# Prologue attention of the first token tile: evacuation of the transposed probabilities, its semaphores, the tensor-engine order, and the timing of the context-column load

A Trainium2 kernel in raw Bass, reviewed for correctness before it was run.

## The reference

~~~python
import numpy as np
import jax
import jax.numpy as jnp
def _softmax(x, axis=-1):
    return jax.nn.softmax(x, axis=axis)
def _gelu(x):
    return jax.nn.gelu(x, approximate=True)
def _silu(x):
    return jax.nn.silu(x)
def _sigmoid(x):
    return jax.nn.sigmoid(x)
def _layernorm(x, axis=-1, eps=1e-05):
    m = jnp.mean(x, axis=axis, keepdims=True)
    v = jnp.var(x, axis=axis, keepdims=True)
    return (x - m) / jnp.sqrt(v + eps)
def _scatter_add(tgt, idx, src, axis=0):
    return tgt.at[idx].add(src)
def _segment_sum(src, seg, n):
    return jax.ops.segment_sum(src, seg, n)
kernel_name = 'mk_xattn_ffn_d1_seqx_r4_77f853'
def setup_inputs(seed: int=0):
    np.random.seed(seed)
    _w = jnp.asarray
    def _rec_inputs():
        import jax
        import jax.numpy as jnp
        _rk = jax.random.key(seed)
        x = 7.22e-05 + 1 * jax.random.normal(jax.random.fold_in(_rk, 1), (8, 256, 256), jnp.float32)
        _lenS = 256 - jax.random.randint(jax.random.fold_in(_rk, 7), (8,), 0, max(1, 256 // 4) + 1, jnp.int32)
        _lenS2 = 256 - jax.random.randint(jax.random.fold_in(_rk, 8), (8,), 0, max(1, 256 // 4) + 1, jnp.int32)
        _ctx_1024P = jax.random.normal(jax.random.fold_in(_rk, 11), (8, 16, 256), jnp.float32)
        _ctx_1024c = jax.random.dirichlet(jax.random.fold_in(_rk, 511), 0.3 * jnp.ones((16,), jnp.float32), (8, 256))
        _ctx_1024t = jnp.einsum('bsk,bkd->bsd', _ctx_1024c, _ctx_1024P)
        _ctx_1024t = _ctx_1024t * jax.lax.rsqrt(jnp.mean(jnp.square(_ctx_1024t)) + 1e-12) * 0.953939
        ctx_1024 = 4.13588e-05 + 0.999923 * (_ctx_1024t + 0.3 * jax.random.normal(jax.random.fold_in(_rk, 611), (8, 256, 256), jnp.float32))
        _validS = jnp.arange(256)[None, :] < _lenS[:, None]
        _validS2 = jnp.arange(256)[None, :] < _lenS2[:, None]
        _causal = jnp.tril(jnp.ones((256, 256), dtype=bool))
        mask_BxS2_ik1 = jnp.where(jnp.broadcast_to(_validS2[:, :], (8, 256)), 1, 0).astype(jnp.int32)
        return (x, ctx_1024, mask_BxS2_ik1)
    x, ctx_1024, mask_BxS2_ik1 = _rec_inputs()
    def _L0_xattn_setup():
        import jax, jax.numpy as jnp
        import numpy as np
        import math
        B, T, EMB = (4, 512, 256)
        PAD_TAIL = 64
        key = jax.random.key(seed)
        kq, kk, kv = jax.random.split(key, 3)
        query = jax.random.normal(kq, (B, T, EMB), dtype=jnp.float32)
        k = jax.random.normal(kk, (B, T, EMB), dtype=jnp.float32)
        value = jax.random.normal(kv, (B, T, EMB), dtype=jnp.float32)
        attention_mask = jnp.concatenate([jnp.ones((B, T - PAD_TAIL), dtype=jnp.int32), jnp.zeros((B, PAD_TAIL), dtype=jnp.int32)], axis=1)
        return {'query': query, 'key': k, 'value': value, 'attention_mask': attention_mask}
    _L0_xattn_all = _L0_xattn_setup()
    _L0_xattn_in = {k: v for k, v in _L0_xattn_all.items() if k in ()}
    del _L0_xattn_all
    def _L0_ffn_setup():
        import jax, jax.numpy as jnp
        import numpy as np
        D_IN, D_HID = (256, 1024)
        def _ternary(key, shape):
            return jax.random.randint(key, shape, -1, 2).astype(jnp.float32)
        def _tlin(x, w, s):
            return jnp.einsum('bsi,oi->bso', x, w) * s
        key = jax.random.key(seed)
        ks = jax.random.split(key, 12)
        inv = lambda fan: 1.0 / np.sqrt(fan).astype(np.float32)
        return {'x': jax.random.normal(ks[0], (4, 512, D_IN), dtype=jnp.float32), 'w1_w': _ternary(ks[1], (D_HID, D_IN)), 'w1_s': jax.random.uniform(ks[2], (D_HID,), dtype=jnp.float32) * inv(D_IN), 'w2_w': _ternary(ks[3], (D_HID, D_IN)), 'w2_s': jax.random.uniform(ks[4], (D_HID,), dtype=jnp.float32) * inv(D_IN), 'h1_w': _ternary(ks[5], (D_HID, D_HID)), 'h1_s': jax.random.uniform(ks[6], (D_HID,), dtype=jnp.float32) * inv(D_HID), 'h2_w': _ternary(ks[7], (D_HID, D_HID)), 'h2_s': jax.random.uniform(ks[8], (D_HID,), dtype=jnp.float32) * inv(D_HID), 'w3_w': _ternary(ks[9], (D_IN, D_HID)), 'w3_s': jax.random.uniform(ks[10], (D_IN,), dtype=jnp.float32) * inv(D_HID)}
    _L0_ffn_all = _L0_ffn_setup()
    _L0_ffn_in = {k: v for k, v in _L0_ffn_all.items() if k in ('w1_w', 'w1_s', 'w2_w', 'w2_s', 'h1_w', 'h1_s', 'h2_w', 'h2_s', 'w3_w', 'w3_s')}
    del _L0_ffn_all
    return {'x': x, 'ctx_1024': ctx_1024, 'mask_BxS2_ik1': mask_BxS2_ik1, 'L0_ffn_w1_w': _L0_ffn_in['w1_w'], 'L0_ffn_w1_s': _L0_ffn_in['w1_s'], 'L0_ffn_w2_w': _L0_ffn_in['w2_w'], 'L0_ffn_w2_s': _L0_ffn_in['w2_s'], 'L0_ffn_h1_w': _L0_ffn_in['h1_w'], 'L0_ffn_h1_s': _L0_ffn_in['h1_s'], 'L0_ffn_h2_w': _L0_ffn_in['h2_w'], 'L0_ffn_h2_s': _L0_ffn_in['h2_s'], 'L0_ffn_w3_w': _L0_ffn_in['w3_w'], 'L0_ffn_w3_s': _L0_ffn_in['w3_s']}
def reference(x, ctx_1024, mask_BxS2_ik1, L0_ffn_w1_w, L0_ffn_w1_s, L0_ffn_w2_w, L0_ffn_w2_s, L0_ffn_h1_w, L0_ffn_h1_s, L0_ffn_h2_w, L0_ffn_h2_s, L0_ffn_w3_w, L0_ffn_w3_s):
    import jax
    import jax.numpy as jnp
    def _L0_xattn_ref(query, key, value, attention_mask):
        import jax, jax.numpy as jnp
        import numpy as np
        import math
        B, T, EMB = (4, 512, 256)
        PAD_TAIL = 64
        Bq, Tq, emb = query.shape
        Tk = key.shape[1]
        scale = 1.0 / math.sqrt(emb)
        scores = jnp.einsum('bqd,bkd->bqk', query, key) * scale
        neg_inf = jnp.float32(-jnp.inf)
        if Tq == Tk:
            causal = jnp.triu(jnp.ones((Tq, Tk), dtype=bool), k=1)
            scores = jnp.where(causal[None, :, :], neg_inf, scores)
        key_pad = (attention_mask == 0)[:, None, :]
        scores = jnp.where(key_pad, neg_inf, scores)
        attn = jax.nn.softmax(scores, axis=-1)
        out = jnp.einsum('bqk,bkd->bqd', attn, value)
        return out
    def _L0_ffn_ref(x, w1_w, w1_s, w2_w, w2_s, h1_w, h1_s, h2_w, h2_s, w3_w, w3_s):
        import jax, jax.numpy as jnp
        import numpy as np
        D_IN, D_HID = (256, 1024)
        def _ternary(key, shape):
            return jax.random.randint(key, shape, -1, 2).astype(jnp.float32)
        def _tlin(x, w, s):
            return jnp.einsum('bsi,oi->bso', x, w) * s
        h = jax.nn.silu(_tlin(x, w1_w, w1_s)) * _tlin(x, w2_w, w2_s)
        h = jax.nn.gelu(_tlin(h, h1_w, h1_s), approximate=False)
        h = jax.nn.gelu(_tlin(h, h2_w, h2_s), approximate=False)
        return _tlin(h, w3_w, w3_s)
    x = x + _L0_xattn_ref(_layernorm(x, axis=-1), ctx_1024, ctx_1024, mask_BxS2_ik1)
    x = x + _L0_ffn_ref(_layernorm(x, axis=-1), L0_ffn_w1_w, L0_ffn_w1_s, L0_ffn_w2_w, L0_ffn_w2_s, L0_ffn_h1_w, L0_ffn_h1_s, L0_ffn_h2_w, L0_ffn_h2_s, L0_ffn_w3_w, L0_ffn_w3_s)
    return x
_drawn_inputs = setup_inputs
def setup_inputs(seed=0):
    import zlib
    import numpy as np
    out = dict(_drawn_inputs(seed))
    spreads = {}
    factors = {}
    for name, (base, spread) in spreads.items():
        noise = np.random.default_rng([zlib.crc32(name.encode()), seed]).standard_normal(out[name].shape)
        drawn = base * np.exp(spread * noise) if base else spread * noise
        out[name] = jnp.asarray(drawn.astype(out[name].dtype))
    for name, factor in factors.items():
        out[name] = (out[name] * factor).astype(out[name].dtype)
    return out
~~~

## The kernel before

This version passed the check below.

~~~python
from contextlib import ExitStack
import concourse.bass as bass
from concourse import mybir
F32 = mybir.dt.float32
F32R = mybir.dt.float32r
BF16 = mybir.dt.bfloat16
I32 = mybir.dt.int32
U16 = mybir.dt.uint16
ALU = mybir.AluOpType
ACT = mybir.ActivationFunctionType
RADD = bass.bass_isa.ReduceOp.add
P = 128
BATCH, SEQ, EMB, HID = 8, 256, 256, 1024
PAIR = 2
TOK = PAIR * SEQ
TILES = BATCH // PAIR
ROWS = TOK // P
EC = EMB // P
HC = HID // P
KEYS = P + SEQ
EPS = 1e-5
SCALE = float(EMB) ** -0.5
MASKED = -1.5e38
FLOOR = -1.0e37
PIECE = 1024
GU_P = 2 * EC * HID // PIECE
H_P = HC * HID // PIECE
DOWN_P = HC * EMB // PIECE
PIECES = GU_P + 2 * H_P + DOWN_P
GATE_UP_A, GATE_UP_B, HID1A, HID1B, HID2A, HID2B, HID2C, DOWN = range(8)
HID1_CHUNKS = {HID1A: (0, 4), HID1B: (4, 8)}
HID2_CHUNKS = {HID2A: (0, 3), HID2B: (3, 5), HID2C: (5, 8)}
SPANS = {GATE_UP_A: (0, GU_P // 2), GATE_UP_B: (GU_P // 2, GU_P), DOWN: (PIECES - DOWN_P, PIECES)}
SPANS.update({seg: (GU_P + a, GU_P + b) for seg, (a, b) in HID1_CHUNKS.items()})
SPANS.update({seg: (GU_P + H_P + a, GU_P + H_P + b) for seg, (a, b) in HID2_CHUNKS.items()})
WARM = (10, 0, 2, 1, 9, 3, 1)
RING = 6
CH = 3 * HC
def xattn_ffn(nc, x, ctx_rows_d, ctx_cols_d, mask_d, weights_d, scales_d, down_scale_d, out):
    staged_d = nc.dram_tensor("weights_staged", [PIECES, P, PIECE], F32).ap()
    x_v = x.rearrange("(t r p) d -> t p r d", p=P, r=ROWS)
    ctx_v = ctx_rows_d.rearrange("(t r p) d -> t p r d", p=P, r=ROWS)
    out_v = out.rearrange("(t r p) d -> t p r d", p=P, r=ROWS)
    stack = ExitStack()
    with stack:
        def sb(name, shape, dt=F32):
            return stack.enter_context(nc.sbuf_tensor(name, shape, dt))
        def sem(name):
            return stack.enter_context(nc.semaphore(name))
        weights = sb("weights", [P, PIECES, PIECE], F32R)
        h_hi = [sb(f"h_hi{n}", [P, HC, TOK], F32R) for n in range(2)]
        h_lo = [sb(f"h_lo{n}", [P, HC, TOK], F32R) for n in range(2)]
        xn_hi = sb("xn_hi", [P, EC, TOK], F32R)
        xn_lo = sb("xn_lo", [P, EC, TOK], F32R)
        x_in = sb("x_in", [P, ROWS, EMB])
        x_attn = sb("x_attn", [P, ROWS, EMB])
        residual = sb("residual", [P, ROWS, EMB])
        ctx_rows = sb("ctx_rows", [P, ROWS, EMB])
        ctx_cols = sb("ctx_cols", [P, EC, TOK])
        mask = sb("mask", [P, PAIR, KEYS])
        work = sb("work", [P, ROWS * EMB])
        turned = sb("turned", [P, EC * TOK])
        gate = sb("gate", [P, 2, TOK])
        act32 = sb("act32", [P, 3, TOK])
        down_scale = sb("down_scale", [P, EMB])
        scales = sb("scales", [P, 4, HC])
        ident = sb("ident", [P, P])
        tri = sb("tri", [P, P])
        scaled = sb("scaled", [P, 2, EMB])
        low_sums = sb("low_sums", [P, PIECES])
        seg_flags = sb("seg_flags", [P, len(SPANS)])
        stats = sb("stats", [P, ROWS, 6])
        mean_var = sb("mean_var", [P, ROWS, 2])
        var_eps = sb("var_eps", [P, ROWS])
        rstd = sb("rstd", [P, ROWS])
        minus_half = sb("minus_half", [P, ROWS])
        row_max = sb("row_max", [P, ROWS])
        neg_max = sb("neg_max", [P, ROWS])
        row_sum = sb("row_sum", [P, ROWS])
        warm_in = sb("warm_in", [P, 1])
        warm = sb("warm", [P, 2])
        inv_sum = sb("inv_sum", [P, ROWS])
        xn = work[:].rearrange("p (r d) -> p r d", r=ROWS)
        probs = work[:, 0:PAIR * KEYS].rearrange("p (b k) -> p b k", b=PAIR)
        q_cols = turned[:].rearrange("p (b c t) -> p b c t", b=PAIR, c=EC)
        test_out = scaled[:].rearrange("p n d -> p (n d)").bitcast(BF16)
        probs_t = turned[:, 0:PAIR * KEYS].rearrange("p (b k) -> p b k", b=PAIR)
        gate_scale, up_scale, h1_scale, h2_scale = (scales[:, n] for n in range(4))
        att = [stack.enter_context(nc.psum_tensor(f"att{n}", [P, 512], F32)) for n in range(2)]
        ring = [stack.enter_context(nc.psum_tensor(f"ring{n}", [P, 512], F32)) for n in range(RING)]
        staged = [sem(f"staged{n}") for n in range(PIECES)]
        loaded = [sem(f"loaded{n}") for n in range(PIECES)]
        scales_in = sem("scales_in")
        down_scale_in = sem("down_scale_in")
        x_loaded = [sem(f"x_loaded{b}") for b in range(PAIR)]
        ctx_cols_in = sem("ctx_cols_in")
        ctx_rows_in = sem("ctx_rows_in")
        mask_loaded = sem("mask_loaded")
        out_stored = sem("out_stored")
        ident_made = sem("ident_made")
        idle_made = sem("idle_made")
        tri_made = sem("tri_made")
        pool_step = sem("pool_step")
        rstd_ready = sem("rstd_ready")
        flag_ready = sem("flag_ready")
        low_summed = sem("low_summed")
        q_evacuated = sem("q_evacuated")
        probs_ready = sem("probs_ready")
        xn_hi_ready = sem("xn_hi_ready")
        residual_set = sem("residual_set")
        gate_done = sem("gate_done")
        hi_done = sem("hi_done")
        gelu_done = sem("gelu_done")
        stats_step = sem("stats_step")
        moments = sem("moments")
        xn_ready = sem("xn_ready")
        maxed = sem("maxed")
        mask_step = sem("mask_step")
        mask_made = sem("mask_made")
        neg_ready = sem("neg_ready")
        inv_ready = sem("inv_ready")
        probs_evac = sem("probs_evac")
        x_attn_done = sem("x_attn_done")
        xn_split = sem("xn_split")
        gated = sem("gated")
        hi_made = sem("hi_made")
        split = sem("split")
        down_free = sem("down_free")
        result_done = sem("result_done")
        q_turned = sem("q_turned")
        scores_done = sem("scores_done")
        probs_turned = sem("probs_turned")
        attended = sem("attended")
        xn_turned = sem("xn_turned")
        gate_mm = sem("gate_mm")
        up_mm = sem("up_mm")
        hid_mm = sem("hid_mm")
        down_mm = sem("down_mm")
        def half(b, q):
            return (b, slice(0, P)) if q == 0 else (b, slice(P, KEYS))
        block = stack.enter_context(nc.Block())
        @block.sync
        def _(sp):
            def load_queries(t):
                for b in range(PAIR):
                    rows = slice(2 * b, 2 * b + 2)
                    sp.dma_start(x_in[:, rows], x_v[t][:, rows]).then_inc(x_loaded[b], 16)
                sp.dma_start(ctx_cols[:], ctx_cols_d[t]).then_inc(ctx_cols_in, 16)
            def load_mask(t):
                sp.dma_start(mask[:].bitcast(I32), mask_d[t].partition_broadcast(P)).then_inc(mask_loaded, 16)
            def load_values(t):
                sp.dma_start(ctx_rows[:], ctx_v[t]).then_inc(ctx_rows_in, 16)
            def load_next(t):
                sp.wait_ge(x_attn_done, ROWS * t)
                load_queries(t)
                load_mask(t)
                load_values(t)
            def stage(n):
                sp.dma_start(staged_d[n], weights_d[n]).then_inc(staged[n], 16)
            def load_piece(n):
                sp.wait_ge(staged[n], 16)
                sp.dma_start(weights[:, n].bitcast(F32), staged_d[n]).then_inc(loaded[n], 16)
            def store(t):
                for r in range(ROWS):
                    sp.wait_ge(result_done, ROWS * t + r + 1)
                    sp.dma_start(out_v[t][:, r], residual[:, r]).then_inc(out_stored, 16)
            load_queries(0)
            load_mask(0)
            stage(0)
            stage(1)
            load_values(0)
            load_piece(0)
            sp.dma_start(scales[:], scales_d).then_inc(scales_in, 16)
            load_piece(1)
            ahead = 2
            for n in range(2, 2 + ahead):
                stage(n)
            for n in range(2, PIECES):
                load_piece(n)
                if n + ahead < PIECES:
                    stage(n + ahead)
                if n == SPANS[HID1A][0]:
                    sp.dma_start(down_scale[:], down_scale_d.partition_broadcast(P)).then_inc(down_scale_in, 16)
                if n == SPANS[HID1A][1] - 1:
                    sp.wait_ge(x_attn_done, ROWS)
                    load_queries(1)
                if n == SPANS[HID1B][1] - 1:
                    load_mask(1)
                    load_values(1)
            with sp.Fori(0, TILES - 2) as t:
                load_next(t + 2)
                store(t)
            for t in range(TILES - 2, TILES):
                store(t)
            sp.wait_ge(out_stored, 16 * ROWS * TILES)
        @block.gpsimd
        def _(pool):
            steps = [0]
            def chain(ins):
                ins.then_inc(pool_step, 1)
                steps[0] += 1
                pool.wait_ge(pool_step, steps[0])
            chain(nc.gpsimd.memset(ident[:], 0.0))
            nc.gpsimd.affine_select(out=ident[:], in_=ident[:], compare_op=ALU.not_equal, fill=1.0, base=0,
                                    pattern=[[-1, P]], channel_multiplier=1).then_inc(ident_made, 1)
            nc.gpsimd.memset(minus_half[:], -0.5).then_inc(ident_made, 1)
            chain(nc.gpsimd.memset(tri[:], 0.0))
            nc.gpsimd.affine_select(out=tri[:], in_=tri[:], compare_op=ALU.is_ge, fill=MASKED, base=0,
                                    pattern=[[-1, P]], channel_multiplier=1).then_inc(tri_made, 1)
            pool.wait_ge(ident_made, 2)
            def make_rstd(t, norm, rows=range(ROWS)):
                pool.wait_ge(moments, ROWS * (2 * t + norm) + rows[-1] + 1)
                cols = slice(rows[0], rows[-1] + 1)
                chain(nc.gpsimd.tensor_scalar(var_eps[:, cols], mean_var[:, cols, 1], 1.0, EPS, ALU.mult, ALU.add))
                nc.gpsimd.tensor_tensor(rstd[:, cols], var_eps[:, cols], minus_half[:, cols], op=ALU.pow
                                        ).then_inc(rstd_ready, len(rows))
            def combine_flag(seg):
                first, end = SPANS[seg]
                pool.wait_ge(low_summed, end)
                while end - first > 1:
                    h = (end - first) // 2
                    chain(nc.gpsimd.tensor_tensor(low_sums[:, first:first + h], low_sums[:, first:first + h],
                                                  low_sums[:, end - h:end], op=ALU.add))
                    end -= h
                nc.gpsimd.partition_all_reduce(seg_flags[:, seg:seg + 1], low_sums[:, first:first + 1], P, RADD
                                               ).then_inc(flag_ready, 1)
            for norm in range(2):
                for b in range(PAIR):
                    make_rstd(0, norm, range(2 * b, 2 * b + 2))
                if norm == 0:
                    combine_flag(GATE_UP_A)
            combine_flag(GATE_UP_B)
            combine_flag(HID1A)
            make_rstd(1, 0)
            for seg in (HID1B, HID2A, HID2B, HID2C):
                combine_flag(seg)
            make_rstd(1, 1)
            combine_flag(DOWN)
            for t in range(2, TILES):
                make_rstd(t, 0)
                make_rstd(t, 1)
        @block.scalar
        def _(act):
            def test_piece(n):
                act.wait_ge(loaded[n], 16)
                if n:
                    act.wait_ge(low_summed, n)
                low = weights[:, n].bitcast(U16)[:, 0:2 * PIECE:2]
                nc.scalar.activation(test_out, low, ACT.Copy, accum_out=low_sums[:, n:n + 1]
                                     ).then_inc(low_summed, 1)
            def evacuate_q(t):
                for b in range(PAIR):
                    act.wait_ge(q_turned, PAIR * t + b + 1)
                    nc.scalar.activation(turned[:, b * 512:(b + 1) * 512], att[b][:], ACT.Copy, scale=SCALE
                                         ).then_inc(q_evacuated, 1)
            def exponentials(t):
                for n in range(ROWS):
                    b, cols = half(n // 2, n % 2)
                    if n % 2 == 0:
                        act.wait_ge(neg_ready, PAIR * t + b + 1)
                    nc.scalar.activation(probs[:, b, cols], probs[:, b, cols], ACT.Exp, bias=neg_max[:, n:n + 1],
                                         accum_out=row_sum[:, n:n + 1]).then_inc(probs_ready, 1)
            def split_xn(t):
                for b in range(PAIR):
                    act.wait_ge(xn_turned, PAIR * t + b + 1)
                    nc.scalar.activation(xn_hi[:, :, b * SEQ:(b + 1) * SEQ],
                                         att[b][:].rearrange("p (c t) -> p c t", c=EC), ACT.Copy
                                         ).then_inc(xn_hi_ready, 1)
            def set_residual(t):
                act.wait_ge(x_attn_done, ROWS * (t + 1))
                if not isinstance(t, int) or t > 0:
                    act.wait_ge(out_stored, 16 * ROWS * t)
                nc.scalar.activation(residual[:], x_attn[:], ACT.Copy).then_inc(residual_set, 1)
            def hi_part(t, c):
                act.wait_ge(gated, HC * t + c + 1)
                nc.scalar.activation(h_hi[0][:, c], act32[:, c % 3], ACT.Copy).then_inc(hi_done, 1)
            def first_layer(t, tests=()):
                for c in range(HC + 1):
                    if c < HC:
                        act.wait_ge(gate_mm, HC * t + c + 1)
                        if c >= 2 or not isinstance(t, int) or t > 0:
                            act.wait_ge(gated, HC * t + c - 1)
                        nc.scalar.activation(gate[:, c % 2], ring[2 * c % RING][:], ACT.Silu,
                                             scale=gate_scale[:, c:c + 1]).then_inc(gate_done, 1)
                    if c >= 1:
                        hi_part(t, c - 1)
                    if c % 2 == 0 and tests:
                        test_piece(tests.pop(0))
            def gelu(t, layer, c):
                n = HC * (layer + 1) + c
                scale = (h1_scale, h2_scale)[layer]
                act.wait_ge(hid_mm, 2 * HC * t + HC * layer + c + 1)
                act.wait_ge(split, CH * t + n - 2)
                nc.scalar.activation(act32[:, n % 3], ring[(2 * HC + HC * layer + c) % RING][:], ACT.Gelu,
                                     scale=scale[:, c:c + 1]).then_inc(gelu_done, 1)
            def tile(t, tests=None, more=True):
                tests = tests or {}
                first_layer(t, tests.get("first layer", []))
                for layer in range(2):
                    for c in range(HC):
                        gelu(t, layer, c)
                        if (layer, c) == (0, 0):
                            set_residual(t)
                        for n in tests.get((layer, c), []):
                            test_piece(n)
                        if more and (layer, c) == (0, HID1_CHUNKS[HID1A][1] - 1):
                            evacuate_q(t + 1)
                        if more and (layer, c) == (0, HC - 1):
                            exponentials(t + 1)
                if more:
                    split_xn(t + 1)
                    nc.scalar.activation(warm[:, 1:2], warm_in[:], ACT.Silu)
            act.wait_ge(down_free, ROWS)
            nc.scalar.activation(warm[:, 0:1], warm_in[:], ACT.Exp)
            evacuate_q(0)
            exponentials(0)
            nc.scalar.activation(warm[:, 1:2], warm_in[:], ACT.Silu)
            for n in range(*SPANS[GATE_UP_A]):
                test_piece(n)
            split_xn(0)
            for n in range(*SPANS[GATE_UP_B]):
                test_piece(n)
            act.wait_ge(scales_in, 16)
            tests = {"first layer": list(range(*SPANS[HID1A]))}
            n = SPANS[HID1A][1]
            for at in ((0, 0), (0, 1), (0, 2), (0, 2), (0, 4), (0, 5), (0, 6), (1, 0), (1, 1), (1, 2), (1, 3), (1, 3),
                       (1, 5), (1, 6)):
                tests.setdefault(at, []).append(n)
                n += 1
            tile(0, tests)
            with act.Fori(1, TILES - 1) as t:
                tile(t)
            tile(TILES - 1, more=False)
        @block.vector
        def _(dve):
            def norm_stats(r, src):
                nc.vector.bn_stats(out=stats[:, r], in_=src[:, r]).then_inc(stats_step, 1)
            def wait_stats(t, norm, r):
                dve.wait_ge(stats_step, ROWS * (2 * t + norm) + r + 1)
            def norm_moments(r):
                nc.vector.bn_aggr(out=mean_var[:, r], in_=stats[:, r]).then_inc(moments, 1)
            def normalise(t, norm, src, r):
                if r % 2 == 0:
                    dve.wait_ge(moments, ROWS * (2 * t + norm) + r + 2)
                    dve.wait_ge(rstd_ready, ROWS * (2 * t + norm) + (r + 2 if isinstance(t, int) and t == 0 else ROWS))
                nc.vector.tensor_scalar(xn[:, r], src[:, r], mean_var[:, r, 0:1], rstd[:, r:r + 1],
                                        ALU.subtract, ALU.mult).then_inc(xn_ready, 1)
            def make_mask(t):
                dve.wait_ge(mask_loaded, 16 * (t + 1))
                nc.vector.tensor_scalar(mask[:], mask[:].bitcast(I32), 0.0, MASKED, ALU.is_equal, ALU.mult
                                        ).then_inc(mask_step, 1)
                dve.wait_ge(mask_step, t + 1)
                for b in range(PAIR):
                    for at in (0, KEYS - P):
                        ins = nc.vector.tensor_tensor(mask[:, b, at:at + P], mask[:, b, at:at + P], tri[:],
                                                      op=ALU.add)
                ins.then_inc(mask_made, 1)
            def wait_scores(t):
                dve.wait_ge(mask_made, t + 1)
                dve.wait_ge(scores_done, PAIR * (t + 1))
            def mask_and_max(t, b):
                for n in (2 * b, 2 * b + 1):
                    _, cols = half(b, n % 2)
                    nc.vector.tensor_tensor_reduce(out=probs[:, b, cols], in0=att[b][:, cols], in1=mask[:, b, cols],
                                                   scale=1.0, scalar=FLOOR, op0=ALU.add, op1=ALU.max,
                                                   accum_out=row_max[:, n:n + 1]).then_inc(maxed, 1)
                dve.wait_ge(maxed, ROWS * t + 2 * b + 2)
                nc.vector.tensor_scalar(neg_max[:, 2 * b:2 * b + 2], row_max[:, 2 * b:2 * b + 2], -1.0, None, ALU.mult
                                        ).then_inc(neg_ready, 1)
            def evacuate_probs(t, b):
                dve.wait_ge(probs_turned, PAIR * t + b + 1)
                nc.vector.tensor_copy(probs_t[:, b], att[b][:, 0:KEYS]).then_inc(probs_evac, 1)
            def add_attention(t, b):
                dve.wait_ge(probs_ready, ROWS * t + 2 * b + 2)
                nc.vector.reciprocal(inv_sum[:, 2 * b:2 * b + 2], row_sum[:, 2 * b:2 * b + 2]).then_inc(inv_ready, 1)
                dve.wait_ge(inv_ready, PAIR * t + b + 1)
                if b == 0 and (not isinstance(t, int) or t > 0):
                    dve.wait_ge(residual_set, t)
                dve.wait_ge(attended, PAIR * t + b + 1)
                for r in (2 * b, 2 * b + 1):
                    nc.vector.scalar_tensor_tensor(out=x_attn[:, r], in0=att[b][:, (r % 2) * EMB:][:, 0:EMB],
                                                   scalar=inv_sum[:, r:r + 1], in1=x_in[:, r],
                                                   op0=ALU.mult, op1=ALU.add).then_inc(x_attn_done, 1)
                dve.wait_ge(x_attn_done, ROWS * t + 2 * b + 2)
                for r in (2 * b, 2 * b + 1):
                    norm_stats(r, x_attn)
            def split_xn(t):
                for b in range(PAIR):
                    toks = slice(b * SEQ, (b + 1) * SEQ)
                    dve.wait_ge(xn_hi_ready, PAIR * t + b + 1)
                    nc.vector.tensor_tensor(xn_lo[:, :, toks], att[b][:].rearrange("p (c t) -> p c t", c=EC),
                                            xn_hi[:, :, toks].bitcast(F32), op=ALU.subtract).then_inc(xn_split, 1)
            def lo_part(t, n, buf, c):
                nc.vector.tensor_tensor(h_lo[buf][:, c], act32[:, n % 3], h_hi[buf][:, c].bitcast(F32),
                                        op=ALU.subtract).then_inc(split, 1)
            def first_layer(t):
                for c in range(HC + 1):
                    if c < HC:
                        dve.wait_ge(up_mm, HC * t + c + 1)
                        dve.wait_ge(gate_done, HC * t + c + 1)
                        if not isinstance(t, int) or CH * t + c - 2 > 0:
                            dve.wait_ge(split, CH * t + c - 2)
                        nc.vector.scalar_tensor_tensor(out=act32[:, c % 3], in0=ring[(2 * c + 1) % RING][:],
                                                       scalar=up_scale[:, c:c + 1], in1=gate[:, c % 2],
                                                       op0=ALU.mult, op1=ALU.mult).then_inc(gated, 1)
                    if c >= 1:
                        dve.wait_ge(hi_done, HC * t + c)
                        lo_part(t, c - 1, 0, c - 1)
            def split_hidden(t, layer, c):
                n = HC * (layer + 1) + c
                buf = (layer + 1) % 2
                dve.wait_ge(gelu_done, 2 * HC * t + HC * layer + c + 1)
                nc.vector.tensor_copy(h_hi[buf][:, c], act32[:, n % 3]).then_inc(hi_made, 1)
                dve.wait_ge(hi_made, 2 * HC * t + HC * layer + c + 1)
                lo_part(t, n, buf, c)
            def results(t):
                dve.wait_ge(down_scale_in, 16)
                dve.wait_ge(residual_set, t + 1)
                for r in range(ROWS):
                    bank = ring[(4 * HC + r) % RING]
                    dve.wait_ge(down_mm, ROWS * t + r + 1)
                    if r >= 2:
                        dve.wait_ge(result_done, ROWS * t + r - 1)
                    nc.vector.tensor_tensor(scaled[:, r % 2], bank[:, 0:EMB], down_scale[:], op=ALU.mult
                                            ).then_inc(down_free, 1)
                    dve.wait_ge(down_free, ROWS * (t + 1) + r + 1)
                    nc.vector.tensor_tensor(residual[:, r], residual[:, r], scaled[:, r % 2], op=ALU.add
                                            ).then_inc(result_done, 1)
            def tile(t, more=True):
                first_layer(t)
                for layer in range(2):
                    for c in range(HC):
                        at = (layer, c) if more else None
                        if at == (0, 1):
                            wait_stats(t + 1, 0, ROWS - 1)
                        if at == (0, HC - 1):
                            wait_scores(t + 1)
                        if at == (1, HID2_CHUNKS[HID2C][0]):
                            wait_stats(t + 1, 1, ROWS - 1)
                        split_hidden(t, layer, c)
                        if at == (0, 0):
                            for r in range(ROWS):
                                if r % 2 == 0:
                                    dve.wait_ge(x_loaded[r // 2], 16 * (t + 2))
                                norm_stats(r, x_in)
                        if at in ((0, 1), (1, HID2_CHUNKS[HID2C][0])):
                            for r in range(ROWS):
                                norm_moments(r)
                        if at == (0, 1):
                            make_mask(t + 1)
                        if at == (0, 2):
                            for r in range(ROWS):
                                normalise(t + 1, 0, x_in, r)
                        if at == (0, HC - 1):
                            for b in range(PAIR):
                                mask_and_max(t + 1, b)
                        if at == (1, HID2_CHUNKS[HID2A][1] - 1):
                            for b in range(PAIR):
                                evacuate_probs(t + 1, b)
                        if at == (1, HID2_CHUNKS[HID2B][1] - 1):
                            for b in range(PAIR):
                                add_attention(t + 1, b)
                        if at == (1, HID2_CHUNKS[HID2C][0] + 1):
                            for r in range(ROWS):
                                normalise(t + 1, 1, x_attn, r)
                if more:
                    split_xn(t + 1)
                results(t)
            nc.vector.memset(warm_in[:], 0.0).then_inc(down_free, ROWS)
            nc.vector.memset(h_lo[0][:, 0].bitcast(F32), 0.0).then_inc(idle_made, 1)
            for b in range(PAIR):
                dve.wait_ge(x_loaded[b], 16)
                for r in (2 * b, 2 * b + 1):
                    norm_stats(r, x_in)
                for r in (2 * b, 2 * b + 1):
                    wait_stats(0, 0, r)
                    norm_moments(r)
            for r in range(ROWS):
                normalise(0, 0, x_in, r)
            dve.wait_ge(tri_made, 1)
            make_mask(0)
            dve.wait_ge(mask_made, 1)
            for b in range(PAIR):
                dve.wait_ge(scores_done, b + 1)
                mask_and_max(0, b)
            for b in range(PAIR):
                evacuate_probs(0, b)
            for b in range(PAIR):
                add_attention(0, b)
                for r in (2 * b, 2 * b + 1):
                    wait_stats(0, 1, r)
                    norm_moments(r)
            for r in range(ROWS):
                normalise(0, 1, x_attn, r)
            split_xn(0)
            dve.wait_ge(scales_in, 16)
            tile(0)
            with dve.Fori(1, TILES - 1) as t:
                tile(t)
            tile(TILES - 1, more=False)
        @block.tensor
        def _(pe):
            def turn_rows(t, norm, done):
                for b in range(PAIR):
                    for r in (2 * b, 2 * b + 1):
                        pe.wait_ge(xn_ready, ROWS * (2 * t + norm) + r + 1)
                        for c in range(EC):
                            at = c * SEQ + r % 2 * P
                            ins = nc.tensor.transpose(att[b][:, at:at + P], xn[:, r, c * P:(c + 1) * P], ident[:])
                    ins.then_inc(done, 1)
            def scores(t):
                pe.wait_ge(ctx_cols_in, 16 * (t + 1))
                for b in range(PAIR):
                    pe.wait_ge(q_evacuated, PAIR * t + b + 1)
                    for q in range(2):
                        _, cols = half(b, q)
                        for c in range(EC):
                            ins = nc.tensor.matmul(att[b][:, cols], q_cols[:, b, c, q * P:(q + 1) * P],
                                                   ctx_cols[:, c, b * SEQ:b * SEQ + (q + 1) * P],
                                                   start=(c == 0), stop=(c == EC - 1))
                    ins.then_inc(scores_done, 1)
            def turn_probs(t, b):
                pe.wait_ge(probs_ready, ROWS * t + 2 * b + 2)
                for n in range(KEYS // P):
                    ins = nc.tensor.transpose(att[b][:, n * P:(n + 1) * P], probs[:, b, n * P:(n + 1) * P],
                                              ident[:])
                ins.then_inc(probs_turned, 1)
            def attend(t, b):
                if b == 0:
                    pe.wait_ge(ctx_rows_in, 16 * (t + 1))
                pe.wait_ge(probs_evac, PAIR * t + b + 1)
                for q in range(2):
                    for k in range(q + 1):
                        n = k + q
                        ins = nc.tensor.matmul(att[b][:, q * EMB:(q + 1) * EMB],
                                               probs_t[:, b, n * P:(n + 1) * P], ctx_rows[:, 2 * b + k],
                                               start=(k == 0), stop=(k == q))
                ins.then_inc(attended, 1)
            def gate_and_up(t, chunks, dt):
                for c in chunks:
                    if c == 0:
                        pe.wait_ge(xn_split, PAIR * (t + 1))
                    elif c in (1, 2):
                        pe.wait_ge(down_free, ROWS * t + 2 * c)
                    else:
                        pe.wait_ge(gated, HC * t + c - 2)
                    for which, done in ((0, gate_mm), (1, up_mm)):
                        bank = ring[(2 * c + which) % RING]
                        for k in range(EC):
                            at = ((c % 2 * 2 + which) * EC + k) * P
                            w = weights[:, c // 2, at:at + P].bitcast(dt)
                            for part in (xn_hi, xn_lo):
                                ins = nc.tensor.matmul(bank[:], w, part[:, k].bitcast(dt),
                                                       start=(k == 0 and part is xn_hi),
                                                       stop=(k == EC - 1 and part is xn_lo))
                        ins.then_inc(done, 1)
            def hidden(t, layer, chunks, dt):
                src = layer % 2
                for c in chunks:
                    if c == 0 and layer == 0:
                        pe.wait_ge(gated, HC * t + HC - 2)
                    elif c == 0:
                        pe.wait_ge(gelu_done, 2 * HC * t + HC - RING + 1)
                    elif c >= RING:
                        pe.wait_ge(gelu_done, 2 * HC * t + HC * layer + c - RING + 1)
                    bank = ring[(2 * HC + HC * layer + c) % RING]
                    for k in range(HC):
                        if c == 0:
                            pe.wait_ge(split, CH * t + HC * layer + k + 1)
                        w = weights[:, GU_P + H_P * layer + c, k * P:(k + 1) * P].bitcast(dt)
                        for part in (h_hi[src], h_lo[src]):
                            ins = nc.tensor.matmul(bank[:], w, part[:, k].bitcast(dt),
                                                   start=(k == 0 and part is h_hi[src]),
                                                   stop=(k == HC - 1 and part is h_lo[src]))
                    ins.then_inc(hid_mm, 1)
            def down(t, dt):
                for r in range(ROWS):
                    bank = ring[(4 * HC + r) % RING]
                    if r == 0:
                        pe.wait_ge(gelu_done, 2 * HC * t + 2 * HC - RING + 1)
                    for k in range(HC):
                        if r == 0:
                            pe.wait_ge(split, CH * t + 2 * HC + k + 1)
                        n, at = divmod(k * EMB, PIECE)
                        w = weights[:, GU_P + 2 * H_P + n, at:at + EMB].bitcast(dt)
                        for part in (h_hi[0], h_lo[0]):
                            ins = nc.tensor.matmul(bank[:, 0:EMB], part[:, k, r * P:(r + 1) * P].bitcast(dt), w,
                                                   start=(k == 0 and part is h_hi[0]),
                                                   stop=(k == HC - 1 and part is h_lo[0]))
                    ins.then_inc(down_mm, 1)
            def segment(seg, products):
                pe.wait_ge(flag_ready, seg + 1)
                flag = pe.value_load(seg_flags[0:1, seg:seg + 1].bitcast(I32), min_val=0, max_val=2**31 - 1)
                with pe.If(flag == 0):
                    products(F32R)
                with pe.Else():
                    products(F32)
            def tile(t, more=True):
                def hidden_segment(seg, layer, span):
                    segment(seg, lambda dt: hidden(t, layer, range(*span), dt))
                segment(GATE_UP_A, lambda dt: gate_and_up(t, range(HC // 2), dt))
                segment(GATE_UP_B, lambda dt: gate_and_up(t, range(HC // 2, HC), dt))
                hidden_segment(HID1A, 0, HID1_CHUNKS[HID1A])
                if more:
                    turn_rows(t + 1, 0, q_turned)
                hidden_segment(HID1B, 0, HID1_CHUNKS[HID1B])
                if more:
                    scores(t + 1)
                hidden_segment(HID2A, 1, HID2_CHUNKS[HID2A])
                if more:
                    for b in range(PAIR):
                        turn_probs(t + 1, b)
                hidden_segment(HID2B, 1, HID2_CHUNKS[HID2B])
                if more:
                    for b in range(PAIR):
                        attend(t + 1, b)
                hidden_segment(HID2C, 1, HID2_CHUNKS[HID2C])
                if more:
                    turn_rows(t + 1, 1, xn_turned)
                segment(DOWN, lambda dt: down(t, dt))
            def stay_busy(n):
                for _ in range(n):
                    nc.tensor.matmul(ring[RING - 1][:], h_lo[0][:, 0, 0:P], h_lo[0][:, 0], start=True, stop=True)
            pe.wait_ge(idle_made, 1)
            stay_busy(WARM[0])
            pe.wait_ge(ident_made, 2)
            turn_rows(0, 0, q_turned)
            stay_busy(WARM[1])
            scores(0)
            stay_busy(WARM[2])
            turn_probs(0, 0)
            stay_busy(WARM[3])
            attend(0, 0)
            turn_probs(0, 1)
            stay_busy(WARM[6])
            attend(0, 1)
            stay_busy(WARM[4])
            turn_rows(0, 1, xn_turned)
            stay_busy(WARM[5])
            with pe.Fori(0, TILES - 1) as t:
                tile(t)
            tile(TILES - 1, more=False)
def kernel(**inputs):
    import numpy as np
    import concourse.bacc as bacc
    from concourse.bass_utils import run_bass_kernel_spmd
    def chunked(w, chunks):
        w = np.asarray(w)
        return w.reshape(chunks, -1, w.shape[1] // P, P).transpose(0, 3, 2, 1)
    x = np.asarray(inputs["x"]).reshape(BATCH * SEQ, EMB)
    ctx = np.asarray(inputs["ctx_1024"])
    key_mask = np.asarray(inputs["mask_BxS2_ik1"])
    gate_up = np.stack([chunked(inputs["L0_ffn_w1_w"], HC), chunked(inputs["L0_ffn_w2_w"], HC)], axis=2)
    gate_up = gate_up.reshape(GU_P, 2, P, PIECE // 2).transpose(0, 2, 1, 3).reshape(GU_P, P, PIECE)
    hidden = [chunked(inputs[f"L0_ffn_h{n}_w"], HC).reshape(H_P, P, PIECE) for n in (1, 2)]
    down = chunked(inputs["L0_ffn_w3_w"], 1).reshape(P, DOWN_P, PIECE).transpose(1, 0, 2)
    scales = np.stack([np.asarray(inputs[f"L0_ffn_{n}_s"]).reshape(HC, P).T for n in ("w1", "w2", "h1", "h2")], axis=1)
    arrays = {
        "in_x": x,
        "in_ctx_rows": ctx.reshape(BATCH * SEQ, EMB),
        "in_ctx_cols": ctx.reshape(TILES, TOK, EC, P).transpose(0, 3, 2, 1),
        "in_mask": np.concatenate([key_mask[:, 0:P], key_mask], axis=1).reshape(TILES, PAIR * KEYS),
        "in_weights": np.concatenate([gate_up, *hidden, down]),
        "in_scales": scales,
        "in_down_scale": np.asarray(inputs["L0_ffn_w3_s"]),
    }
    arrays = {k: np.ascontiguousarray(a) for k, a in arrays.items()}
    nc = bacc.Bacc("TRN2", target_bir_lowering=False, num_devices=1)
    args = [nc.dram_tensor(k, a.shape, mybir.dt.from_np(a.dtype), kind="ExternalInput").ap() for k, a in arrays.items()]
    out = nc.dram_tensor("out_dram", (BATCH * SEQ, EMB), F32, kind="ExternalOutput").ap()
    xattn_ffn(nc, *args, out)
    results = run_bass_kernel_spmd(nc, [arrays], core_ids=[0])
    return results.results[0]["out_dram"].reshape(BATCH, SEQ, EMB)
~~~

## The change

The first tile's attention has no other work to hide behind, so the change shortens that chain. TensorE transposes the probabilities of both batches back to back. VectorE then evacuates batch 0 and ScalarE evacuates batch 1 side by side, with `probs_evac` split into one semaphore per batch so that each product waits only for its own copy. The load of `ctx_cols` becomes `load_keys`, and for tile 1 it moves behind the weight pieces of HID1B, so that it no longer delays weights needed sooner.

~~~diff
--- before.py
+++ after.py
@@ -118,9 +118,9 @@
         mask_step = sem("mask_step")
         mask_made = sem("mask_made")
         neg_ready = sem("neg_ready")
         inv_ready = sem("inv_ready")
-        probs_evac = sem("probs_evac")
+        probs_evac = [sem(f"probs_evac{b}") for b in range(PAIR)]
         x_attn_done = sem("x_attn_done")
         xn_split = sem("xn_split")
         gated = sem("gated")
         hi_made = sem("hi_made")
@@ -144,16 +144,18 @@
             def load_queries(t):
                 for b in range(PAIR):
                     rows = slice(2 * b, 2 * b + 2)
                     sp.dma_start(x_in[:, rows], x_v[t][:, rows]).then_inc(x_loaded[b], 16)
+            def load_keys(t):
                 sp.dma_start(ctx_cols[:], ctx_cols_d[t]).then_inc(ctx_cols_in, 16)
             def load_mask(t):
                 sp.dma_start(mask[:].bitcast(I32), mask_d[t].partition_broadcast(P)).then_inc(mask_loaded, 16)
             def load_values(t):
                 sp.dma_start(ctx_rows[:], ctx_v[t]).then_inc(ctx_rows_in, 16)
             def load_next(t):
                 sp.wait_ge(x_attn_done, ROWS * t)
                 load_queries(t)
+                load_keys(t)
                 load_mask(t)
                 load_values(t)
             def stage(n):
                 sp.dma_start(staged_d[n], weights_d[n]).then_inc(staged[n], 16)
@@ -164,8 +166,9 @@
                 for r in range(ROWS):
                     sp.wait_ge(result_done, ROWS * t + r + 1)
                     sp.dma_start(out_v[t][:, r], residual[:, r]).then_inc(out_stored, 16)
             load_queries(0)
+            load_keys(0)
             load_mask(0)
             stage(0)
             stage(1)
             load_values(0)
@@ -184,8 +187,9 @@
                 if n == SPANS[HID1A][1] - 1:
                     sp.wait_ge(x_attn_done, ROWS)
                     load_queries(1)
                 if n == SPANS[HID1B][1] - 1:
+                    load_keys(1)
                     load_mask(1)
                     load_values(1)
             with sp.Fori(0, TILES - 2) as t:
                 load_next(t + 2)
@@ -313,8 +317,10 @@
             act.wait_ge(down_free, ROWS)
             nc.scalar.activation(warm[:, 0:1], warm_in[:], ACT.Exp)
             evacuate_q(0)
             exponentials(0)
+            act.wait_ge(probs_turned, PAIR)
+            nc.scalar.activation(probs_t[:, 1], att[1][:, 0:KEYS], ACT.Copy).then_inc(probs_evac[1], 1)
             nc.scalar.activation(warm[:, 1:2], warm_in[:], ACT.Silu)
             for n in range(*SPANS[GATE_UP_A]):
                 test_piece(n)
             split_xn(0)
@@ -368,9 +374,9 @@
                 nc.vector.tensor_scalar(neg_max[:, 2 * b:2 * b + 2], row_max[:, 2 * b:2 * b + 2], -1.0, None, ALU.mult
                                         ).then_inc(neg_ready, 1)
             def evacuate_probs(t, b):
                 dve.wait_ge(probs_turned, PAIR * t + b + 1)
-                nc.vector.tensor_copy(probs_t[:, b], att[b][:, 0:KEYS]).then_inc(probs_evac, 1)
+                nc.vector.tensor_copy(probs_t[:, b], att[b][:, 0:KEYS]).then_inc(probs_evac[b], 1)
             def add_attention(t, b):
                 dve.wait_ge(probs_ready, ROWS * t + 2 * b + 2)
                 nc.vector.reciprocal(inv_sum[:, 2 * b:2 * b + 2], row_sum[:, 2 * b:2 * b + 2]).then_inc(inv_ready, 1)
                 dve.wait_ge(inv_ready, PAIR * t + b + 1)
@@ -482,10 +488,9 @@
             dve.wait_ge(mask_made, 1)
             for b in range(PAIR):
                 dve.wait_ge(scores_done, b + 1)
                 mask_and_max(0, b)
-            for b in range(PAIR):
-                evacuate_probs(0, b)
+            evacuate_probs(0, 0)
             for b in range(PAIR):
                 add_attention(0, b)
                 for r in (2 * b, 2 * b + 1):
                     wait_stats(0, 1, r)
@@ -527,9 +532,9 @@
                 ins.then_inc(probs_turned, 1)
             def attend(t, b):
                 if b == 0:
                     pe.wait_ge(ctx_rows_in, 16 * (t + 1))
-                pe.wait_ge(probs_evac, PAIR * t + b + 1)
+                pe.wait_ge(probs_evac[b], t + 1)
                 for q in range(2):
                     for k in range(q + 1):
                         n = k + q
                         ins = nc.tensor.matmul(att[b][:, q * EMB:(q + 1) * EMB],
@@ -627,14 +632,13 @@
             turn_rows(0, 0, q_turned)
             stay_busy(WARM[1])
             scores(0)
             stay_busy(WARM[2])
-            turn_probs(0, 0)
-            stay_busy(WARM[3])
-            attend(0, 0)
-            turn_probs(0, 1)
-            stay_busy(WARM[6])
-            attend(0, 1)
+            for b in range(PAIR):
+                turn_probs(0, b)
+                stay_busy(1)
+            for b in range(PAIR):
+                attend(0, b)
             stay_busy(WARM[4])
             turn_rows(0, 1, xn_turned)
             stay_busy(WARM[5])
             with pe.Fori(0, TILES - 1) as t:
~~~

## The check

The check is the build for the chip, then a run in the instruction-level simulator with its race detector on. The run must end, and the outputs must be finite and agree with the reference within bounds. The ways it can end:

A. it passes
B. a data race: two accesses to the same memory (SBUF, PSUM or DRAM) that nothing orders, a PSUM bank conflict among them
C. a semaphore race: a wait that different increments can meet, or an increment or clear that is not ordered with a wait and can change what the wait sees
D. deadlock or hang: instructions wait on each other for ever, whether the build finds the cycle, the simulator stops, or the run times out
E. NaN or inf turns up in an output or on the way
F. wrong values: finite, but they differ from the reference by more than the check allows
G. a read of memory that was never written or still holds another tile's data, or an access out of bounds
H. the build refuses the kernel: no space, an operand or instruction that the hardware rules do not allow, or a check of the builder such as low-precision accumulation
I. the chip stops the program with an error

## The review, before the run

**`turned`, the riskiest buffer.** It holds `q_cols` (batch 0 in columns 0:512, batch 1 in 512:1024) and later `probs_t` (0:384 and 384:768). The new ScalarE copy writes 384:768, which overlaps the queries of both batches.
- It runs after `act.wait_ge(probs_turned, PAIR)`. TensorE raises that count to 2 only in `turn_probs(0, 1)`, after `scores(0)` has read every query column.
- The earlier `evacuate_q(0)` writes are ordered through `q_evacuated`, TensorE and `probs_turned`.
- VectorE's simultaneous write covers 0:384, which is disjoint.
- The next writer is `evacuate_q(1)`. It waits for `q_turned` of tile 1, which TensorE raises after both `attend(0, b)` calls have waited for the copies and read them.

**PSUM `att[0]` and `att[1]`.** `turn_probs(0, 1)` now precedes `attend(0, 0)`.
- It overwrites the scores in `att[1]`, which VectorE reads in `mask_and_max(0, 1)`. It waits for `probs_ready` of 4. ScalarE reaches that only after `neg_ready` of 2, which VectorE raises after `maxed` of 4. The read is closed.
- ScalarE's read of `att[1]` follows the transposes and ends before `attend(0, 1)`, because of `pe.wait_ge(probs_evac[b], t + 1)`.
- VectorE touches only `att[0]` during that read. It comes back to `att[1]` after `attended` of 2. No two engines share a bank.
- `stay_busy` writes only `ring[5]`.

**`work` (`probs` and `xn`).** VectorE no longer waits for `probs_turned` of 2 in the prologue. `normalise(0, 1)` still follows both `add_attention` calls. They wait for `probs_ready` of 4 (ScalarE's exponentials) and `attended` of 2 (issued after both transposes read `probs`). The lost wait is covered.

**`probs_evac` counts.** This deserves the least trust, because `probs_evac[1]` is the one semaphore here with two incrementing engines.
- Index 0 gets VectorE's prologue increment plus one in each of tiles 0, 1 and 2, making 4.
- Index 1 gets one from ScalarE and three from VectorE, making 4.
- `attend` waits for 1, 2, 3 and 4 on each, so the counts match.
- VectorE's first increment of index 1 needs `probs_turned` of 4. TensorE gives that only after `attend(0, 1)` has met its wait for 1, which only ScalarE's increment can do. The increments and the wait are therefore ordered. With a single shared semaphore, VectorE's and ScalarE's increments would have been unordered. The split removes that.

**Deadlock.** ScalarE finishes `exponentials(0)` before its new wait, so TensorE can do both transposes. `attend(0, 0)` needs VectorE's copy, which needs only `probs_turned` of 1. `attend(0, 1)` needs ScalarE's copy.
- GpSimd's `combine_flag(GATE_UP_A)` stands before `make_rstd(0, 1)` and needs ScalarE's `test_piece` calls, which now follow the copy. The copy depends on nothing from `make_rstd(0, 1)`, so there is no cycle.

**`ctx_cols`.** `load_keys(0)` keeps its place. `load_keys(1)` is issued at n = 11, and SP has already passed `sp.wait_ge(x_attn_done, ROWS)` at n = 7. That wait implies `attended` of 2, hence the end of `scores(0)`.
- `scores(1)` waits for `ctx_cols_in` of 32.
- The weight loads that SP performs first wait only for `staged`, so nothing waits backwards.
- `load_next` calls `load_keys` in its old position. Each later load is issued after the previous tile's attention, so two loads never share the semaphore in flight.

**Shapes, numerics, resources.** The source and destination of the copy are both [128, 384] fp32. `ACT.Copy` without a scale is already used for `residual`. The PSUM skill page lets ScalarE read PSUM. Every use of `probs_evac` is indexed. One more semaphore brings the total to about 100, below the 256 on the core that the skill's overview gives, of which some are reserved. SBUF and PSUM allocations are unchanged, and the attention arithmetic is the same.

Chances: A 92%, B 2%, C 2.5%, D 1%, E 0.3%, F 0.7%, G 0.5%, H 0.7%, I 0.3%.

Forecast: A.

## The result

The version passed the check.

## An earlier try

An earlier version of this change failed with a semaphore race:

~~~text
SemaphoreRace: Activation (I-320) increments semaphore 174:probs_evac from 1 to 2 and is not ordered after PE (I-1602)'s wait for it >= 1, which can be met by DVE (I-845) (incremented it to 1) and also by this update: on hardware the wait may pass after either.
~~~

From that version to this one:

~~~diff
--- before.py
+++ after.py
@@ -119,7 +119,7 @@
         mask_made = sem("mask_made")
         neg_ready = sem("neg_ready")
         inv_ready = sem("inv_ready")
-        probs_evac = sem("probs_evac")
+        probs_evac = [sem(f"probs_evac{b}") for b in range(PAIR)]
         x_attn_done = sem("x_attn_done")
         xn_split = sem("xn_split")
         gated = sem("gated")
@@ -319,7 +319,7 @@
             evacuate_q(0)
             exponentials(0)
             act.wait_ge(probs_turned, PAIR)
-            nc.scalar.activation(probs_t[:, 1], att[1][:, 0:KEYS], ACT.Copy).then_inc(probs_evac, 1)
+            nc.scalar.activation(probs_t[:, 1], att[1][:, 0:KEYS], ACT.Copy).then_inc(probs_evac[1], 1)
             nc.scalar.activation(warm[:, 1:2], warm_in[:], ACT.Silu)
             for n in range(*SPANS[GATE_UP_A]):
                 test_piece(n)
@@ -375,7 +375,7 @@
                                         ).then_inc(neg_ready, 1)
             def evacuate_probs(t, b):
                 dve.wait_ge(probs_turned, PAIR * t + b + 1)
-                nc.vector.tensor_copy(probs_t[:, b], att[b][:, 0:KEYS]).then_inc(probs_evac, 1)
+                nc.vector.tensor_copy(probs_t[:, b], att[b][:, 0:KEYS]).then_inc(probs_evac[b], 1)
             def add_attention(t, b):
                 dve.wait_ge(probs_ready, ROWS * t + 2 * b + 2)
                 nc.vector.reciprocal(inv_sum[:, 2 * b:2 * b + 2], row_sum[:, 2 * b:2 * b + 2]).then_inc(inv_ready, 1)
@@ -533,7 +533,7 @@
             def attend(t, b):
                 if b == 0:
                     pe.wait_ge(ctx_rows_in, 16 * (t + 1))
-                pe.wait_ge(probs_evac, PAIR * t + b + 1)
+                pe.wait_ge(probs_evac[b], t + 1)
                 for q in range(2):
                     for k in range(q + 1):
                         n = k + q
~~~

## Which parts matter

Each of these was run through the same check:

- the change without its part at lines 317 to 317 (from `nc.scalar.activation(warm[:, 1:2], warm_in[:], ACT.Silu)`) of the kernel before: deadlocked ("DeadlockException: Deadlock detected! / simulate(): machine quiescent with 49 timeline(s) still parked — deadlock: /   core 0 I-1604: parked on DeviceAcquire { device: Engine { engine: PE, component: WAIT_STAGE }, role: OTHER, parts: DeviceParts { mask: 65535, mode: 0 } }")

## Why

**The split of `probs_evac`.** The earlier try decides this place. It had the same ScalarE copy, but one shared semaphore and the wait `PAIR * t + b + 1`. That expression is 1 only for t = 0, b = 0, so the reported wait belongs to `attend(0, 0)`. ScalarE's increment after its copy of batch 1 could meet that wait as well as VectorE's increment for batch 0. On hardware, `attend(0, 0)` could then read `probs_t[:, 0]` before VectorE had written it.

With `pe.wait_ge(probs_evac[b], t + 1)`, the wait of `attend(0, 0)` looks only at index 0, which VectorE alone increments. Index 1 still has two incrementing engines, but they are kept apart:
- TensorE's wait for 1 in `attend(0, 1)` can be met only by ScalarE.
- VectorE's first increment of index 1 waits for `probs_turned` of `PAIR * 1 + 1 + 1` = 4.
- TensorE raises `probs_turned` to 4 in `turn_probs(1, 1)`, which follows `attend(0, 1)` in its program.

Each index gets 4 increments in all. Index 0 gets one in VectorE's prologue and three from its tiles 0, 1 and 2. Index 1 gets one from ScalarE and three from VectorE. The waits are 1, 2, 3 and 4 on each.

**The ScalarE copy as the only prologue producer of index 1.** The run without the insertion at that line deadlocked. In TensorE's code, `attend(0, 1)` with its wait for `probs_evac[1]` comes first, and the tile loop with `turn_probs(1, 1)` comes later. In VectorE's code, `add_attention(0, 1)` with its wait for `attended` of 2 comes first, and `evacuate_probs(1, 1)` comes later, inside `tile(0)`. Without the copy, TensorE waits for an increment that VectorE can make only past its wait for `attended`. That count reaches 2 only at the end of `attend(0, 1)`. The message's instruction number is not tied to a line here.

**`turned`.** The copy writes columns 384:768, over the queries of both batches. `act.wait_ge(probs_turned, PAIR)` puts it after `turn_probs(0, 1)`, and so after every query read of `scores(0)`. VectorE's copy writes 0:384 and is disjoint. The next writer, `evacuate_q(1)`, waits for `q_turned` of tile 1, which TensorE raises after both prologue products. A wait for 1 instead of `PAIR` would let ScalarE read `att[1]` while `turn_probs(0, 1)` writes it (not run).

**`att[1]`.** `turn_probs(0, 1)` now comes before `attend(0, 0)` and overwrites the scores in `att[1]`. It waits for `probs_ready` of 4, which lies behind `neg_ready` of 2 and `maxed` of 4, so VectorE has finished reading them. ScalarE's read ends before `attend(0, 1)` writes the bank.

**`work`.** VectorE no longer waits for `probs_turned` of 2 in the prologue. `normalise(0, 1)` overwrites `probs` only after `add_attention(0, 1)` has waited for `attended` of 2, and TensorE issues that product after both transposes.

**`ctx_cols`.** `load_keys(1)` is issued at n = 11. SP passed `sp.wait_ge(x_attn_done, ROWS)` at n = 7, which lies behind the reads of `scores(0)`. `scores(1)` still waits for 32.

**What stays open.** The new TensorE order and the moved key load were not run apart from each other, so no run shows whether either could stand alone. Nothing shown measures any gain in time.

## On a chip

The race detector's pass shows that the modelled accesses are ordered, but not that the side-by-side copies shorten the prologue on a chip; nothing shown measures that. Batch 1's probabilities now pass through ScalarE's `ACT.Copy` in the first tile, and the byte-for-byte matches that the Trainium skill's SBUF page reports for fp32 ScalarE copies with PSUM operands were measured on other access patterns, so equality to the last bit with VectorE's copy is not shown here.

## The review in hindsight

The forecast was right. The deciding step was the one on `probs_evac[1]`: VectorE's first increment of it "needs `probs_turned` of 4. TensorE gives that only after `attend(0, 1)` has met its wait for 1, which only ScalarE's increment can do." That is the chain which makes two incrementing engines acceptable on one semaphore.

The review also saw that a single shared semaphore would not have held, which is the fault of the earlier try. It put this slightly loosely, as VectorE's and ScalarE's increments being "unordered". The tool's complaint is sharper, since it names the wait: with the two increments unordered, and ScalarE's not ordered after TensorE's wait for at least 1, either increment can satisfy that wait.

Its statement that only ScalarE can meet the first wait on index 1 agrees with the deadlock of the run without the insertion. The semaphore total of "about 100" is a loose estimate: the code declares 92. Nothing rests on the difference.

## What to carry to other kernels

When part of a job moves to a second engine, look at every semaphore that the old engine counted alone. If both engines now increment it with nothing ordering them, a wait for the first item can be met by the second item's increment, as the race in the earlier try shows. Giving each item its own semaphore keeps the other item's increment away from that wait. Where a second engine later increments the same index, check that each such increment lies behind the first one or behind the wait that the first one serves. Count the first increment of each split semaphore as well, because a wait whose only early producer is left out can deadlock, as the run without the insertion did.
